# A change to a kernel

A Trainium2 kernel in raw Bass. Each change is traced through the code before it is run; then its result is given, and at the end why.

## The inputs

From the reference program:

~~~python
kernel_name = 'mk_xattn_ffn_d4_seqx_r4_4601e8'
~~~

The reference program's inputs, by name, type and shape:

~~~text
x: float32 [8, 512, 256]
ctx_1024: float32 [8, 512, 256]
mask_BxS2_if0: int32 [8, 512]
mask_Bx1x1xS2_bf1: bool [8, 1, 1, 512]
L0_xattn_Wk: float32 [256, 256]
L0_xattn_bk: float32 [256]
L0_xattn_Wv: float32 [256, 256]
L0_xattn_bv: float32 [256]
L0_xattn_Wq: float32 [256, 256]
L0_xattn_bq: float32 [256]
L0_xattn_Woff: float32 [80, 256]
L0_xattn_boff: float32 [80]
L0_xattn_Wo: float32 [256, 256]
L0_xattn_bo: float32 [256]
L0_ffn_router_w: float32 [256, 14]
L0_ffn_w1: float32 [14, 256, 512]
L0_ffn_b1: float32 [14, 512]
L0_ffn_w2: float32 [14, 512, 256]
L0_ffn_b2: float32 [14, 256]
L1_xattn_Wq: float32 [256, 256]
L1_xattn_bq: float32 [256]
L1_xattn_Wk: float32 [256, 256]
L1_xattn_bk: float32 [256]
L1_xattn_Wv: float32 [256, 256]
L1_xattn_bv: float32 [256]
L1_xattn_Wo: float32 [256, 256]
L1_xattn_bo: float32 [256]
L1_ffn_w1: float32 [1024, 256]
L1_ffn_b1: float32 [1024]
L1_ffn_w2: float32 [256, 1024]
L1_ffn_b2: float32 [256]
L2_xattn_W_Q: float32 [256, 1024]
L2_xattn_W_K: float32 [256, 1024]
L2_xattn_W_V: float32 [256, 1024]
L2_xattn_W_O: float32 [1024, 256]
L2_ffn_W_r: float32 [256, 256]
L2_ffn_W_k: float32 [256, 256]
L2_ffn_W_v: float32 [256, 256]
L2_ffn_mu_r: float32 [256]
L2_ffn_mu_k: float32 [256]
L3_xattn_Wq: float32 [256, 256]
L3_xattn_bq: float32 [256]
L3_xattn_Wk: float32 [256, 256]
L3_xattn_bk: float32 [256]
L3_xattn_Wv: float32 [256, 256]
L3_xattn_bv: float32 [256]
L3_xattn_Wo: float32 [256, 256]
L3_xattn_bo: float32 [256]
L3_ffn_g1: float32 [256]
L3_ffn_w_qkv: float32 [256, 768]
L3_ffn_w_o: float32 [256, 256]
L3_ffn_g2: float32 [256]
L3_ffn_w_router: float32 [256, 8]
L3_ffn_w1: float32 [8, 256, 512]
L3_ffn_w2: float32 [8, 512, 256]
~~~

## The kernel

This version passes the check below. Parts that the changes do not touch are left out, as marked.

~~~python
from contextlib import ExitStack
import concourse.bass as bass
from concourse import mybir
F32 = mybir.dt.float32
BF16 = mybir.dt.bfloat16
I32 = mybir.dt.int32
U32 = mybir.dt.uint32
ACT = mybir.ActivationFunctionType
ALU = mybir.AluOpType
AX_X = mybir.AxisListType.X
P = 128
B, S, D = 8, 512, 256
QT = S // P
TILES = B * QT
DK = D // P
H = 16
SLOT = 32
LN_EPS = 1e-5
RMS_EPS = 1e-6
NEG = -1e30
# ... lines 21 to 26 stand in the diff
        self.nc, self.ctx, self.dram = nc, ctx, dram
        self.n = 0
        def sb(name, shape, dt=F32):
            return ctx.enter_context(nc.sbuf_tensor(name, shape, dt))
        self.x = sb("x_res", [P, TILES, D])
        self.nT = sb("normed_T", [P, DK, B * S])
# ... lines 33 to 39 stand in the diff
        self.stage_sems.append(self.nc.alloc_semaphore(name=f"{name}_{self.n}"))
        return self.stage_sems[-1]
    def end_stage(self):
        self.nc.clear_and_free_semaphores(self.stage_sems)
        self.nc.all_engine_barrier()
        self.stage_sems = []
# ... lines 46 to 60 stand in the diff
            pool.wait_ge(memset_done, 1)
            nc.gpsimd.affine_select(out=C.ident[:], in_=C.ones[:], compare_op=ALU.is_equal, fill=0.0, base=0,
                                    pattern=[[-1, P]], channel_multiplier=1).then_inc(made, 1)
    C.end_stage()
def norm_stage(nc, C, keep=None, gain=None, layer=True, src=None):
    src = C.x if src is None else src
    uid = C.n
    with ExitStack() as ctx:
        def sb(name, shape, dt=F32):
            return ctx.enter_context(nc.sbuf_tensor(f"{name}_{uid}", shape, dt))
# ... lines 71 to 77 left out
        turned = [ctx.enter_context(nc.psum_tensor(f"turned{i}_{uid}", [P, S], F32)) for i in range(2 * DK)]
        gain_loaded, var_ready, std_ready = C.sem("gain_loaded"), C.sem("var_ready"), C.sem("std_ready")
        normed_ready, turned_ready, copied = C.sem("normed_ready"), C.sem("turned_ready"), C.sem("copied")
        norms = int(layer) + int(gain is not None)
        with nc.Block() as block:
            if gain is not None:
                @block.sync
                def _(sp):
                    sp.dma_start(gain_row[:], gain.partition_broadcast(P)).then_inc(gain_loaded, 16)
# ... lines 87 to 136 left out
            def _(pe):
                with pe.Fori(0, B // 2) as pair:
                    for u in range(2):
                        b = pair * 2 + u
                        pe.wait_ge(normed_ready, b + 1)
                        pe.wait_ge(copied, pair * 2)
                        for k in range(DK):
                            for t in range(QT):
                                ins = nc.tensor.transpose(turned[2 * u + k][:, t * P:(t + 1) * P],
                                                          normed[:, u, t, k * P:(k + 1) * P], C.ident[:])
                        ins.then_inc(turned_ready, 1)
            @block.scalar
            def _(act):
                with act.Fori(0, B // 2) as pair:
                    for u in range(2):
                        b = pair * 2 + u
                        for n in range(norms):
                            rms = gain is not None and n == norms - 1
                            act.wait_ge(var_ready, b * norms + n + 1)
                            nc.scalar.activation(std[:, int(rms)], sq[:], ACT.Sqrt,
                                                 bias=C.eps[:, int(rms):int(rms) + 1]).then_inc(std_ready, 1)
                        act.wait_ge(turned_ready, b + 1)
                        for k in range(DK):
                            ins = nc.scalar.activation(C.nT[:, k, batch_cols(b)], turned[2 * u + k][:], ACT.Copy)
                        ins.then_inc(copied, 1)
# ... lines 162 to 166 left out
        def _(sp):
            sp.dma_start(C.dram["out"].rearrange("b (t p) d -> p (b t) d", p=P), C.x[:]).then_inc(stored, 16)
            sp.wait_ge(stored, 16)
def attention_stage(nc, C, w, hd, cross=True, causal=False, rope=False, biased=False, masked=False, res=None):
    res = C.x if res is None else res
    uid = C.n
    slot = max(hd, SLOT)
    HG = P // slot
    G = H // HG
    U = HG * QT
# ... lines 177 to 180 left out
    with ExitStack() as ctx:
        def sb(name, shape, dt=F32):
            return ctx.enter_context(nc.sbuf_tensor(f"{name}_{uid}", shape, dt))
        def psum(name, n):
            return [ctx.enter_context(nc.psum_tensor(f"{name}{i}_{uid}", [P, 512], F32)) for i in range(n)]
# ... lines 186 to 201 left out
        added = sb("added", [P, D])
# ... lines 203 to 215 left out
        weights, prepared = C.sem("weights"), C.sem("prepared")
# ... lines 217 to 219 left out
        turned, copied, summed = C.sem("turned"), C.sem("copied"), C.sem("summed")
        normalised, headsT_turned, headsT_copied = C.sem("normalised"), C.sem("headsT_turned"), C.sem("headsT_copied")
        out_ready, out_taken = C.sem("out_ready"), C.sem("out_taken")
# ... lines 223 to 237 left out
        with nc.Block() as block:
            @block.sync
            def _(sp):
                for to, of in loads:
                    sp.dma_start(to[:], of).then_inc(weights, 16)
            @block.gpsimd
            def _(pool):
                pool.wait_ge(weights, 16 * len(loads))
                with pool.Fori(0, B) as b:
                    pool.wait_ge(projected, b * G)
                    nc.gpsimd.tensor_copy(kv_chunk[:], kvT[:, :, batch_cols(b)]).then_inc(kv_staged, 1)
                    with pool.Fori(0, G // 2) as pair:
                        for u in range(2):
                            g = pair * 2 + u
                            pool.wait_ge(projected, b * G + pair * 2)
                            for m in names:
                                nc.gpsimd.tensor_copy(w_g[m][u][:], w_all[m][:, :, bass.ds(g * P, P)]) \
                                    .then_inc(w_staged, 1)
# ... lines 256 to 339 left out
            def _(act):
                act.wait_ge(prepared, 1)
                with act.Fori(0, B) as b:
                    with act.Fori(0, G // 2) as pair:
                        for u in range(2):
                            g = pair * 2 + u
                            n = b * G + g
                            if not rope:
                                act.wait_ge(projected, n + 1)
                                nc.scalar.activation(q[u][:], ps_proj[0][:], ACT.Identity, scale=scale,
                                                     bias=bq[:, bass.ds(g, 1)] if biased else 0.0)
                                nc.scalar.activation(k[u][:], ps_proj[1][:], ACT.Identity,
                                                     bias=bk[:, bass.ds(g, 1)] if biased else 0.0).then_inc(q_ready, 1)
                            for s in range(U):
# ... lines 354 to 357 left out
                                nc.scalar.activation(probs[s % 3][:, :cols], ps_s[s % 2][:, :cols], ACT.Exp,
                                                     bias=neg_max[:, s % 4:s % 4 + 1],
                                                     accum_out=sums[u][:, s:s + 1]).then_inc(exp_done, 1)
            @block.vector
            def _(dve):
# ... lines 363 to 369 left out
                with dve.Fori(0, B) as b:
                    with dve.Fori(0, G // 2) as pair:
                        for u in range(2):
# ... lines 373 to 410 left out
                            of = ps_o[u][:, :U * hd].rearrange("p (h t d) -> p t h d", h=HG, t=QT)
# ... lines 412 to 416 left out
                    for t in range(QT):
                        dve.wait_ge(out_ready, b * QT + t + 1)
                        x_tile = res[:, b * QT + t, :]
# ... lines 420 to 427 left out
def stage_tensors(nc, ctx, uid):
    def sb(name, shape, dt=F32):
        return ctx.enter_context(nc.sbuf_tensor(f"{name}_{uid}", shape, dt))
    def psum(name, n, dt=F32):
        return [ctx.enter_context(nc.psum_tensor(f"{name}{i}_{uid}", [P, 2048 // mybir.dt.size(dt)], dt)) for i in range(n)]
    return sb, psum
def channel_mix_stage(nc, C, w):
    with ExitStack() as ctx:
        sb, psum = stage_tensors(nc, ctx, C.n)
# ... lines 437 to 441 left out
        gate, gated = sb("gate", [P, 2, D]), sb("gated", [P, D])
        ps_k, ps_o = psum("ps_k", 2 * DK), psum("ps_rv", QT)
        weights, mixed_ready, k_ready = C.sem("weights"), C.sem("mixed_ready"), C.sem("k_ready")
        k_acted, out_ready, gate_ready, out_taken = C.sem("k_acted"), C.sem("out_ready"), C.sem("gate_ready"), C.sem("out_taken")
        with nc.Block() as block:
            @block.sync
            def _(sp):
                for to, of in ((wr, w["r"]), (wk, w["k"]), (wv, w["v"])):
                    sp.dma_start(to[:], of.rearrange("(c p) n -> p c n", p=P)).then_inc(weights, 16)
                sp.dma_start(mu[:], w["mu"]).then_inc(weights, 16)
# ... lines 452 to 509 left out
            def _(act):
                with act.Fori(0, B // 2) as pair:
                    for u in range(2):
                        b = pair * 2 + u
                        for t in range(QT):
                            act.wait_ge(out_ready, b * QT + t + 1)
                            if t >= 2:
                                act.wait_ge(out_taken, b * QT + t - 1)
                            else:
                                act.wait_ge(out_taken, b * QT)
                            nc.scalar.activation(gate[:, t % 2, :], ps_o[t][:, :D], ACT.Sigmoid).then_inc(gate_ready, 1)
    C.end_stage()
def router_stage(nc, C, w, experts, share, capacity=None, add=None):
    E, N = experts, TILES * experts
    BITS = 30
    with ExitStack() as ctx:
        sb, psum = stage_tensors(nc, ctx, C.n)
# ... lines 527 to 537 left out
            over = sb("over", [P, TILES, E])
            equal = sb("equal", [P, E, TILES])
            before, zeros = sb("before", [P, E, TILES]), sb("zeros", [P, TILES])
            lower = sb("lower", [P, P])
        ps_l, ps_t, ps_c, ps_e = psum("ps_logits", 2), psum("ps_turned", 2), psum("ps_counts", 1), psum("ps_equal", 2)
        weights, logitsT_ready, logitsT_copied = C.sem("weights"), C.sem("logitsT_ready"), C.sem("logitsT_copied")
        turned, taken, less_max, exp_ready = C.sem("turned"), C.sem("taken"), C.sem("less_max"), C.sem("exp_ready")
        counts_ready, counted, zeroed = C.sem("counts_ready"), C.sem("counted"), C.sem("zeroed")
# ... lines 546 to 554 left out
            def _(sp):
                for to, of in loads:
                    sp.dma_start(to[:], of).then_inc(weights, 16)
            @block.gpsimd
            def _(pool):
                nc.gpsimd.memset(logitsT[:], 0.0).then_inc(zeroed, 1)
            @block.scalar
            def _(act):
                act.wait_ge(zeroed, 1)
                with act.Fori(0, B // 2) as pair:
                    for u in range(2):
                        b = pair * 2 + u
                        act.wait_ge(logitsT_ready, b + 1)
                        nc.scalar.activation(logitsT[:E, u, :], ps_l[u][:E, :], ACT.Copy).then_inc(logitsT_copied, 1)
                act.wait_ge(less_max, 1)
                nc.scalar.activation(probs[:], probs[:], ACT.Exp).then_inc(exp_ready, 1)
# ... lines 571 to 686 left out
def experts_stage(nc, C, w1, w2, experts, share, func, b1=None, b2=None):
    E, FK = experts, FFN // P
    with ExitStack() as ctx:
        sb, psum = stage_tensors(nc, ctx, C.n)
# ... lines 691 to 696 left out
        ps_h, ps_y = psum("ps_hidden", FK), psum("ps_out", QT)
        loaded = [C.sem(f"expert_loaded{u}") for u in range(2)]
        hid_ready, hid_acted, out_ready, out_taken = C.sem("hid_ready"), C.sem("hid_acted"), C.sem("out_ready"), C.sem("out_taken")
# ... lines 700 to 702 left out
            def _(sp):
                with sp.Fori(0, E // 2) as pair:
                    for u in range(2):
                        e = pair * 2 + u
                        sp.wait_ge(out_taken, pair * (2 * B * QT))
                        sp.dma_start(w1_e[u][:], w1[e].rearrange("(c p) f -> p c f", p=P)).then_inc(loaded[u], 16)
                        sp.dma_start(w2_e[u][:], w2[e].rearrange("(c p) n -> p c n", p=P)).then_inc(loaded[u], 16)
                        if b1 is not None:
                            sp.dma_start(b1_e[u][:], b1[e]).then_inc(loaded[u], 16)
                            sp.dma_start(b2_e[u][:], b2[e].partition_broadcast(P)).then_inc(loaded[u], 16)
# ... lines 713 to 738 left out
            def _(act):
                with act.Fori(0, E // 2) as epair:
                    for u in range(2):
                        e = epair * 2 + u
                        with act.Fori(0, B // 2) as bpair:
                            for v in range(2):
                                m = e * B + bpair * 2 + v
                                for f in range(FK):
                                    act.wait_ge(hid_ready, m * FK + f + 1)
                                    act.wait_ge(out_ready, (e * B + bpair * 2) * QT)
                                    nc.scalar.activation(hid[v][:, f, :], ps_h[f][:], func,
                                                         bias=b1_e[u][:, f:f + 1] if b1 is not None else 0.0) \
                                        .then_inc(hid_acted, 1)
# ... lines 752 to 770 left out
def quantised_stage(nc, C, w):
    F = 1024
    FK = F // P
    with ExitStack() as ctx:
        sb, psum = stage_tensors(nc, ctx, C.n)
# ... lines 776 to 780 left out
        b1, b2 = sb("b1", [P, FK]), sb("b2", [P, DK])
# ... lines 782 to 789 left out
        rows = sb("scale_and_bias_rows", [P, 2, D])
# ... lines 791 to 799 left out
        ps_h, ps_o = psum("ps_hidden", 4), psum("ps_out", 2)
        loaded, w_ready, w_turned, w_copied = C.sem("loaded"), C.sem("w_ready"), C.sem("w_turned"), C.sem("w_copied")
        top_ready, top_reduced, n_scaled = C.sem("top_ready"), C.sem("top_reduced"), C.sem("in_scale_ready")
        relu_ready, n_ready = C.sem("relu_ready"), C.sem("n_ready")
        hid_ready, hid_maxed, diag_ready, rows_ready = C.sem("hid_ready"), C.sem("hid_maxed"), C.sem("diag_ready"), C.sem("rows_ready")
        scales_ready, hid2_ready, relu2_ready = C.sem("scales_ready"), C.sem("hid2_ready"), C.sem("relu2_ready")
        hq_ready, out_ready, out_taken = C.sem("hq_ready"), C.sem("out_ready"), C.sem("out_taken")
# ... lines 807 to 822 left out
            def _(sp):
                sp.dma_start(w1[:], w["w1"].rearrange("(c p) d -> p c d", p=P)).then_inc(loaded, 16)
                sp.dma_start(w2[:], w["w2"].rearrange("(c p) f -> p c f", p=P)).then_inc(loaded, 16)
                sp.dma_start(b1[:], w["b1"]).then_inc(loaded, 16)
                sp.dma_start(b2[:], w["b2"]).then_inc(loaded, 16)
            @block.gpsimd
            def _(pool):
                for i in range(2):
                    pool.wait_ge(top_ready, i + 1)
                    nc.gpsimd.partition_all_reduce(top_all[:, i:i + 1], top[:], P, bass.bass_isa.ReduceOp.max) \
                        .then_inc(top_reduced, 1)
# ... lines 834 to 993 left out
def deformable_stage(nc, C, w):
    HD, ROWS = D // H, S + 1
    N = H * NK
    HALF = H // 2
    NH = HALF * NK
    PAIR = 4 * HD
    with ExitStack() as ctx:
        sb, psum = stage_tensors(nc, ctx, C.n)
        table = [nc.dram_tensor(f"kv_table{u}", [H * ROWS, PAIR], F32, kind="Internal").ap() for u in range(2)]
# ... lines 1003 to 1014 left out
        pos, whole, over = sb("pos", [P, QT, N]), sb("whole", [P, QT, N]), sb("over", [P, QT, N])
# ... lines 1016 to 1023 left out
        zeros = sb("zeros", [H, PAIR])
        heads, headsT = sb("heads_out", [P, QT, D]), sb("heads_out_T", [P, DK, S])
        added = sb("added", [P, D])
        ps_kv, ps_q, ps_qT = psum("ps_kv", 2), psum("ps_q", 2), psum("ps_qT", 2)
        ps_off, ps_o = psum("ps_off", 1), psum("ps_out", 1)
        loaded, zeroed, staged = C.sem("loaded"), C.sem("zeroed"), C.sem("staged")
# ... lines 1030 to 1040 left out
        out_ready, out_taken = C.sem("out_ready"), C.sem("out_taken")
# ... lines 1042 to 1270 left out
def stacked_attention_stage(nc, C, w, cross=True, causal=False, rope=False, biased=False, masked=False, res=None):
    res = C.x if res is None else res
    uid = C.n
    HD = D // H
    HH, HQ = H // DK, H // DK // 2
    U = HQ * QT
    BLOCKS = {"q": ((0, 0, 3, True), (3, 1, 2, True), (5, 2, 1, True)),
              "k": ((0, 0, 3, False), (3, 0, 2, False), (5, 0, 1, False))}
    MAX_PARTS = 2
    MAX_ROW = 6 * HD + int(masked)
    ROWS = MAX_ROW + MAX_PARTS
# ... lines 1282 to 1286 left out
    with ExitStack() as ctx:
        sb, psum = stage_tensors(nc, ctx, uid)
# ... lines 1289 to 1297 left out
        parts_dram = {m: [nc.dram_tensor(f"{m}_parts_dram{c}_{uid}", [3, HD, HH, S], BF16, kind="Internal").ap()
# ... lines 1299 to 1305 left out
        added = sb("added", [P, D])
        if rope:
            cos, sin = sb("cos", [P, S]), sb("sin", [P, S])
            turn = sb("turn", [P, S])
# ... lines 1310 to 1320 left out
        weights, prepared, cleared = C.sem("weights"), C.sem("prepared"), C.sem("cleared")
# ... lines 1322 to 1330 left out
        summed, copied = C.sem("summed"), C.sem("copied")
        outs_turned, normalised = C.sem("outs_turned"), C.sem("normalised")
        turned, headsT_ready, out_ready = C.sem("turned"), C.sem("headsT_ready"), C.sem("out_ready")
# ... lines 1334 to 1350 left out
        def steps(eng, project, values, quad, output):
# ... lines 1352 to 1356 left out
            def batch(b, last):
                more = 0 if last else 1
# ... lines 1359 to 1373 left out
        with nc.Block() as block:
            @block.sync
            def _(sp):
# ... lines 1377 to 1394 left out
                def stack_quad(b, g, writes):
                    c, x = g // 2, g % 2
                    own = slice(x * HQ, (x + 1) * HQ)
                    sp.wait_ge(written[c], writes)
                    for m in "qk":
                        for row, part, n, over in BLOCKS[m]:
                            rows = stack[m][c][row * HD:(row + n) * HD, own, :]
                            of = parts_dram[m][c][part:part + n if not over else part + 1, :, own, :] \
                                .rearrange("i d h t -> i d (h t)")
                            if over:
                                of = of.broadcast_to([n, HD, HQ * S])
# ... lines 1406 to 1448 left out
            def _(pe):
# ... lines 1450 to 1508 left out
                def sums(b, g, i):
                    c, m = g // 2, b * 4 + g
                    if i == 0:
                        pe.wait_ge(copied, m)
# ... lines 1513 to 1519 left out
                def turn_outputs(b, g):
                    m = b * 4 + g
                    pe.wait_ge(copied, m + 1)
# ... lines 1523 to 1527 left out
                def quad(now, ahead):
# ... lines 1529 to 1537 left out
                    if ahead is not None:
# ... lines 1539 to 1543 left out
                        nc.tensor.transpose(ps_m[:, :P], neg_max[ahead[1] % 2][:], C.ident[:]).then_inc(max_turned, 1)
                    if now is not None:
                        sums(*now, QT - 1)
                def output(b, at0, at1):
                    taken = (taken0, taken1)
                    turn_outputs(b, 3)
                    for c in range(DK):
# ... lines 1551 to 1555 left out
                        ins.then_inc(turned, 1)
                    for t in range(QT):
# ... lines 1558 to 1562 left out
                        ins.then_inc(out_ready, 1)
# ... lines 1564 to 1566 left out
            def _(act):
                act.wait_ge(prepared, 1)
                act.sem_inc(exp_done, 1)
                def project(b, c, at0, at1):
                    n = b * DK + c
                    for i, (m, ready, by, bank, taken) in enumerate((("q", q_projected, scale, 0, taken0),
# ... lines 1573 to 1577 left out
                        if rope:
                            act.wait_ge(roped, 2 * n + i + 1)
                            nc.scalar.activation(parts[m][:, 0, :], full[m][:], ACT.Copy).then_inc(full_ready, 1)
# ... lines 1581 to 1586 left out
                def copy_outputs(b, g):
                    act.wait_ge(summed, (b * 4 + g + 1) * QT + 1)
                    act.wait_ge(outs_turned, b * 4 + g)
                    nc.scalar.activation(outs[:], ps_o[:], ACT.Copy).then_inc(copied, 1)
# ... lines 1591 to 1604 left out
                def output(b, at0, at1):
                    copy_outputs(b, 3)
                    for c in range(DK):
                        act.wait_ge(turned, b * DK + c + 1)
                        nc.scalar.activation(headsT[:, c, :], ps_p[c][:], ACT.Copy).then_inc((taken0, taken1)[c], 1)
# ... lines 1610 to 1613 left out
            def _(dve):
                dve.wait_ge(weights, 16 * len(loads))
# ... lines 1616 to 1630 left out
                dve.sem_inc(maxed, 1)
                def project(b, c, at0, at1):
                    if rope:
                        n = b * DK + c
                        for i, (m, ready, by) in enumerate((("q", q_projected, scale), ("k", k_projected, 1.0))):
# ... lines 1636 to 1642 left out
                            nc.vector.tensor_tensor(full[m][:], full[m][:], turn[:], ALU.add).then_inc(roped, 1)
                            dve.drain()
                def values(b, c, at0):
                    dve.wait_ge(v_projected, b * DK + c + 1)
                    of = ps_p[0][:].rearrange("p (t h d) -> p t h d", t=QT, h=HH)
                    if biased:
                        by = bv[:, c * P:(c + 1) * P].rearrange("p (h d) -> p h d", h=HH).unsqueeze(1) \
                            .broadcast_to([P, QT, HH, HD])
                        nc.vector.tensor_tensor(v[c][:, :, :, :HD], of, by, ALU.add).then_inc(v_ready, 1)
                    else:
                        nc.vector.tensor_copy(v[c][:, :, :, :HD], of).then_inc(v_ready, 1)
                    dve.drain().then_inc(taken0, 1)
                def normalise(b, g):
                    dve.wait_ge(outs_turned, b * 4 + g + 1)
                    of = ps_m[:].rearrange("p (t h w) -> p t h w", h=HQ, t=QT)
# ... lines 1658 to 1662 left out
                def quad(now, ahead):
                    if now is not None and now[1] and ahead is None:
                        normalise(now[0], now[1] - 1)
                    if ahead is not None:
                        b, g = ahead
                        m, x = b * 4 + g, g % 2
                        for h in range(HQ):
                            for t in range(QT):
                                dve.wait_ge(scored, m * U + h * QT + t + 1)
                                nc.vector.tensor_reduce(neg_max[x][:, h * QT + t:h * QT + t + 1],
                                                        ps_s[t % 2][:, :keys(t)], AX_X, ALU.max, negate=True).then_inc(maxed, 1)
# ... lines 1674 to 1679 left out
                        nc.vector.tensor_tensor(max_parts[x][:, 1, :], ps_m[:U, :P], max_parts[x][:, 0, :], ALU.subtract)
                        dve.drain().then_inc(max_split, 1)
                def output(b, at0, at1):
                    normalise(b, 3)
                    for t in range(QT):
                        dve.wait_ge(out_ready, b * QT + t + 1)
                        x_tile = res[:, b * QT + t, :]
                        taken = (taken0, taken1)[t % 2]
                        if biased:
                            nc.vector.tensor_tensor(added[:], ps_p[t % 2][:, :D], bo[:], ALU.add).then_inc(taken, 1)
                            dve.drain()
                            nc.vector.tensor_tensor(x_tile, x_tile, added[:], ALU.add)
                            dve.drain()
                        else:
# ... lines 1694 to 1699 stand in the diff
        share = ctx.enter_context(nc.sbuf_tensor("share", [P, TILES, E0], F32))
        share0, share3 = share, share[:, :, :E3]
        y = C.ctxT[:].rearrange("p c (t d) -> p (c t) d", d=D)
        def cross(l, hd, **more):
            norm_stage(nc, C)
            w = {n: d[f"{l}_w{n}"] for n in "qkvo"}
            if more.get("biased"):
                w.update({n: d[f"{l}_{n}"] for n in ("bq", "bk", "bv", "bo")})
            if more.get("masked"):
                w["mask"] = d["mask"]
            if hd == 16:
                stacked_attention_stage(nc, C, w, **more)
            else:
                attention_stage(nc, C, w, hd, **more)
# ... lines 1714 to 1720 stand in the diff
        def ffn2():
            norm_stage(nc, C)
            channel_mix_stage(nc, C, dict(r=d["L2_wr"], k=d["L2_wk2"], v=d["L2_wv2"], mu=d["L2_mu"]))
        def ffn3():
            norm_stage(nc, C, keep=y, gain=d["L3_g1"])
            stacked_attention_stage(nc, C, {n: d[f"L3f_{n}"] for n in ("q", "k", "q_swap", "k_swap", "v", "o", "cos", "sin", "future")},
                                    cross=False, causal=True, rope=True, res=y)
# ... lines 1728 to 1734 stand in the diff
                "wkv", "bkv", "wq", "bq", "bq_col", "woff", "boff", "shift", "wo", "bo", "mask", "row")})),
            "L0f": ffn0,
            "L1x": lambda: cross("L1", 16, biased=True),
            "L1f": ffn1,
            "L2x": lambda: cross("L2", 64),
# ... lines 1740 to 1746 left out
def lay_out(a):
    import numpy as np
    o = {"x": a["x"], "ctx_T": a["ctx_1024"].reshape(B * S, D).T}
    for l in ("L1", "L3"):
# ... lines 1751 to 1754 left out
        o[f"{l}_bq"], o[f"{l}_bk"] = (a[f"{l}_xattn_b{n}"].reshape(DK, P).T for n in "qk")
# ... lines 1756 to 1758 left out
    o["mask"] = a["mask_Bx1x1xS2_bf1"].reshape(1, B * S).view(np.uint8)
    o["L0_wkv"] = np.concatenate([a[f"L0_xattn_W{n}"].T.reshape(D, H, 16) for n in "kv"], axis=2).reshape(D, 2 * D)
    o["L0_bkv"] = np.concatenate([a[f"L0_xattn_b{n}"].reshape(H, 16) for n in "kv"], axis=1).reshape(2 * D)
    o["L0_wq"], o["L0_bq"] = a["L0_xattn_Wq"].T, a["L0_xattn_bq"]
    o["L0_bq_col"] = a["L0_xattn_bq"].reshape(DK, P).T
    o["L0_woff"], o["L0_boff"] = a["L0_xattn_Woff"].T, a["L0_xattn_boff"]
    o["L0_wo"], o["L0_bo"] = a["L0_xattn_Wo"].T, a["L0_xattn_bo"]
    o["L0_mask"] = a["mask_BxS2_if0"].reshape(B, QT, P).transpose(2, 0, 1)
# ... lines 1767 to 1774 stand in the diff
    o["L2_mu"] = np.stack([a[f"L2_ffn_mu_{n}"].reshape(DK, P).T for n in "rk"], axis=1)
    o["L3_g1"], o["L3_g2"] = a["L3_ffn_g1"], a["L3_ffn_g2"]
    q, k, v = np.split(a["L3_ffn_w_qkv"], 3, axis=1)
# ... lines 1778 to 1784 stand in the diff
    pair = feature // 2
    sign = np.where(feature % 2 == 0, -1.0, 1.0)[:, None]
    o["L3f_cos"] = (np.cos(angle).T[pair]).astype(np.float32)
    o["L3f_sin"] = (np.sin(angle).T[pair] * sign).astype(np.float32)
    later = np.triu(np.ones((P, P)), 1)
    o["L3f_future"] = (np.stack([later, later.T], axis=1) * NEG).astype(np.float32)
    o["lower"] = np.triu(np.ones((P, P), np.float32), 1)
    o["first0"], o["first3"] = np.arange(E0, 0, -1, dtype=np.float32), np.arange(E3, 0, -1, dtype=np.float32)
    return {k: np.ascontiguousarray(v) for k, v in o.items()}
def kernel(**inputs):
    import numpy as np
# ... lines 1796 to 1798 left out
    arrays = {f"in_{k}": v for k, v in lay_out({k: np.asarray(v) for k, v in inputs.items()}).items()}
    d = {k[3:]: nc.dram_tensor(k, v.shape, mybir.dt.from_np(v.dtype), kind="ExternalInput").ap() for k, v in arrays.items()}
# ... lines 1801 to 1803 left out
~~~

## The check

Each version is built for the chip and then run in the instruction-level simulator with its race detector on. The run must end, and the outputs must be finite and agree with the reference within bounds. A version can fail by a data race, a semaphore race, a deadlock, NaN or inf, wrong values, a read of memory that it has not written, or a refusal by the build. The simulator fills memory that was never written with NaN and refuses most reads of bytes that still belong to an earlier tile. The race detector takes semaphore waits and drains, with what follows from them, as order. Queue order serves between TensorE's matmuls and transposes, except in the row-tile case below; on another engine it does not order a compute instruction's write after an earlier compute instruction's read, whatever the distance. It also counts as data races, when nothing orders them, two engines on one PSUM bank and 32-partition quadrant, reads included; two matmuls from different row tiles of one tiling mode into one bank and quadrant; and two Pool instructions in which different Q7 cores both read or both write the same 16 partitions, the cores being counted from each operand's start partition. A wait on an engine's compute instruction covers its earlier compute instructions. Most reads of SBUF or PSUM bytes last written under another tensor's name are refused, padding included.

## Change 1, to the kernel above

~~~diff
--- before.py
+++ after.py
@@ -21,6 +21,7 @@
 ROUND = 1.5 * 2.0 ** 23
 NK = 5
 E0, E3, FFN = 14, 8, 512
+SLOTS0, SLOT_ROWS = 30, 30 * 2 * P
 CAP = 320
 class Core:
     def __init__(self, nc, ctx, dram):
@@ -33,7 +34,10 @@
         self.ctxT = sb("ctx_T", [P, DK, B * S])
         self.ident = sb("ident", [P, P])
         self.ones = sb("ones", [P, P])
+        self.zeros = sb("zeros", [P, D])
         self.eps = sb("eps", [P, 2])
+        self.sorted = nc.dram_tensor("sorted_tokens", [SLOT_ROWS + P, D], F32, kind="Internal").ap()
+        self.sorted_zeroed = nc.alloc_semaphore(name="sorted_zeroed")
         self.stage_sems = []
     def sem(self, name):
         self.n += 1
@@ -46,15 +50,20 @@
 def batch_cols(b):
     return bass.ds(b * S, S)
 def load_stage(nc, C):
+    zeros_made = C.sem("zeros_made")
     loaded, made, memset_done = C.sem("loaded"), C.sem("made"), C.sem("memset")
     with nc.Block() as block:
         @block.sync
         def _(sp):
+            sp.wait_ge(zeros_made, 1)
+            sp.dma_start(C.sorted.rearrange("(n p) d -> p n d", p=P),
+                         C.zeros[:].unsqueeze(1).broadcast_to([P, SLOT_ROWS // P + 1, D])).then_inc(C.sorted_zeroed, 16)
             sp.dma_start(C.x[:], C.dram["x"].rearrange("b (t p) d -> p (b t) d", p=P)).then_inc(loaded, 16)
             sp.dma_start(C.ctxT[:], C.dram["ctx_T"].rearrange("(k p) t -> p k t", p=P)).then_inc(loaded, 16)
             sp.wait_ge(loaded, 32)
         @block.gpsimd
         def _(pool):
+            nc.gpsimd.memset(C.zeros[:], 0.0).then_inc(zeros_made, 1)
             nc.gpsimd.memset(C.ones[:], 1.0).then_inc(memset_done, 1)
             nc.gpsimd.memset(C.eps[:, 0:1], LN_EPS).then_inc(made, 1)
             nc.gpsimd.memset(C.eps[:, 1:2], RMS_EPS).then_inc(made, 1)
@@ -1694,6 +1703,303 @@
                             nc.vector.tensor_tensor(x_tile, x_tile, ps_p[t % 2][:, :D], ALU.add).then_inc(taken, 1)
                 steps(dve, project, values, quad, output)
     C.end_stage()
+def sparse_experts_stage(nc, C, weights, experts, share, func, R, SLOTS, picks, lower, b2=None):
+    E, FK = experts, FFN // P
+    N = TILES * E
+    R_ROWS = R * P
+    ROWS = SLOTS * R_ROWS
+    W1, W2 = DK * FFN, FK * D
+    WIDTH = W1 + W2 + (FK if b2 is not None else 0)
+    with ExitStack() as ctx:
+        sb, psum = stage_tensors(nc, ctx, C.n)
+        results = nc.dram_tensor(f"expert_results_{C.n}", [ROWS, D], F32, kind="Internal").ap()
+        below = sb("below", [P, P])
+        marks, marks_pos = sb("marks", [P, E, TILES]), sb("marks_pos", [P, E, TILES])
+        same = sb("same", [P, E, TILES])
+        zeros = sb("zeros", [P, TILES])
+        number, slots, ends, base = sb("number", [P, E]), sb("slots", [P, E]), sb("ends", [P, E]), sb("base", [P, E])
+        row_of = sb("row_of", [P, picks, TILES])
+        gate = sb("gate", [P, picks, TILES])
+        spare = sb("spare", [P, picks, TILES])
+        to_row, from_row = sb("to_row", [P, picks, TILES], U32), sb("from_row", [P, picks, TILES], U32)
+        idx = [sb(f"idx{u}", [P, picks, QT], U32) for u in range(2)]
+        w_idx = [sb(f"w_idx{u}", [P, 2], U32) for u in range(2)]
+        partition, slot_no = sb("partition", [P, 1]), sb("slot_no", [P, SLOTS])
+        passed, expert_of = sb("passed", [P, SLOTS, E]), sb("expert_of", [P, SLOTS])
+        w_row, b2_row = sb("w_row", [P, SLOTS], U32), sb("b2_row", [P, SLOTS], U32)
+        chunk = [sb(f"chunk{u}", [P, DK, S]) for u in range(2)]
+        rows = [sb(f"rows{u}", [P, QT, D]) for u in range(2)]
+        w_e = [sb(f"expert_weights{u}", [P, WIDTH]) for u in range(2)]
+        b2_e = [sb(f"b2_{u}", [P, D]) for u in range(2)] if b2 is not None else None
+        slot_in, slot_T = [sb(f"slot_in{u}", [P, R, D]) for u in range(2)], [sb(f"slot_T{u}", [P, DK, R_ROWS]) for u in range(2)]
+        hidden = [sb(f"hidden{u}", [P, FK, R_ROWS]) for u in range(2)]
+        slot_out = [sb(f"slot_out{u}", [P, R, D]) for u in range(2)]
+        result = [sb(f"result{u}", [P, QT, picks, D]) for u in range(2)]
+        ps_x, ps_h, ps_y = psum("ps_turned", 2), psum("ps_hidden", FK), psum("ps_out", 2)
+        loaded, numbered = C.sem("loaded"), C.sem("numbered")
+        marked, counted, placed = C.sem("marked"), C.sem("counted"), C.sem("placed")
+        turned, copied, idx_ready = C.sem("turned"), C.sem("copied"), C.sem("idx_ready")
+        scattered = [C.sem(f"scattered{u}") for u in range(2)]
+        chunk_ready = C.sem("chunk_ready")
+        begun = C.sem("begun")
+        w_got, in_got, out_stored = ([C.sem(f"{n}{u}") for u in range(2)] for n in ("weights_got", "slot_loaded", "slot_stored"))
+        in_turned, in_copied, hid_ready, hid_acted = C.sem("in_turned"), C.sem("in_copied"), C.sem("hid_ready"), C.sem("hid_acted")
+        out_ready, out_taken = C.sem("out_ready"), C.sem("out_taken")
+        added = C.sem("added")
+        result_got = [C.sem(f"result_got{u}") for u in range(2)]
+        PER_W = 16 * (2 if b2 is not None else 1)
+        HALF_SLOTS = SLOTS // 2
+        def col(a, n):
+            return a[:].unsqueeze(2).broadcast_to([P, E, n])
+        with nc.Block() as block:
+            @block.sync
+            def _(sp):
+                sp.dma_start(below[:], lower).then_inc(loaded, 16)
+                for u in range(2):
+                    sp.wait_ge(scattered[u], B // 2 * 16 * QT * picks)
+                def load(s, u):
+                    sp.dma_start(slot_in[u][:], C.sorted[bass.ds(s * R_ROWS, R_ROWS), :].rearrange("(r p) d -> p r d", p=P)) \
+                        .then_inc(in_got[u], 16)
+                def store(s, u):
+                    sp.wait_ge(out_taken, (s + 1) * R)
+                    sp.dma_start(results[bass.ds(s * R_ROWS, R_ROWS), :].rearrange("(r p) d -> p r d", p=P), slot_out[u][:]) \
+                        .then_inc(out_stored[u], 16)
+                load(0, 0)
+                load(1, 1)
+                with sp.Fori(0, HALF_SLOTS - 1) as pair:
+                    for u in range(2):
+                        store(pair * 2 + u, u)
+                        sp.wait_ge(in_turned, pair * 2 + (u + 1))
+                        load(pair * 2 + (u + 2), u)
+                store(SLOTS - 2, 0)
+                store(SLOTS - 1, 1)
+            @block.gpsimd
+            def _(pool):
+                nc.gpsimd.iota(partition[:], [[0, 1]], base=0, channel_multiplier=1,
+                               allow_small_or_imprecise_dtypes=True).then_inc(numbered, 1)
+                nc.gpsimd.iota(slot_no[:], [[1, SLOTS]], base=0, channel_multiplier=0,
+                               allow_small_or_imprecise_dtypes=True).then_inc(numbered, 1)
+                pool.wait_ge(C.sorted_zeroed, 16)
+                with pool.Fori(0, B // 2) as pair:
+                    for u in range(2):
+                        b = pair * 2 + u
+                        pool.wait_ge(idx_ready, 1)
+                        pool.wait_ge(scattered[u], pair * (16 * QT * picks))
+                        nc.gpsimd.tensor_copy(idx[u][:], to_row[:, :, bass.ds(b * QT, QT)])
+                        pool.drain()
+                        pool.wait_ge(copied, (b + 1) * QT)
+                        pool.sem_inc(begun, 1)
+                        for t in range(QT):
+                            for k in range(picks):
+                                nc.gpsimd.indirect_dma_start(
+                                    C.sorted, bass.IndirectOffsetOnAxis(ap=idx[u][:, k, t:t + 1], axis=0),
+                                    rows[u][:, t, :], None).then_inc(scattered[u], 16)
+                def fetch(s, u):
+                    nc.gpsimd.tensor_copy(w_idx[u][:, 0:1], w_row[:, bass.ds(s, 1)])
+                    nc.gpsimd.tensor_copy(w_idx[u][:, 1:2], b2_row[:, bass.ds(s, 1)])
+                    pool.drain()
+                    nc.gpsimd.indirect_dma_start(w_e[u][:], None, weights,
+                                                 bass.IndirectOffsetOnAxis(ap=w_idx[u][:, 0:1], axis=0)).then_inc(w_got[u], 16)
+                    if b2 is not None:
+                        nc.gpsimd.indirect_dma_start(b2_e[u][:], None, b2,
+                                                     bass.IndirectOffsetOnAxis(ap=w_idx[u][:, 1:2], axis=0)).then_inc(w_got[u], 16)
+                fetch(0, 0)
+                fetch(1, 1)
+                with pool.Fori(0, HALF_SLOTS - 1) as pair:
+                    for u in range(2):
+                        pool.wait_ge(out_taken, (pair * 2 + (u + 1)) * R)
+                        pool.sem_inc(begun, 1)
+                        fetch(pair * 2 + (u + 2), u)
+                for u in range(2):
+                    pool.wait_ge(out_stored[u], HALF_SLOTS * 16)
+                with pool.Fori(0, B // 2) as pair:
+                    for u in range(2):
+                        b = pair * 2 + u
+                        pool.wait_ge(added, b)
+                        nc.gpsimd.tensor_copy(idx[u][:], from_row[:, :, bass.ds(b * QT, QT)])
+                        pool.drain()
+                        for t in range(QT):
+                            for k in range(picks):
+                                nc.gpsimd.indirect_dma_start(
+                                    result[u][:, t, k, :], None, results,
+                                    bass.IndirectOffsetOnAxis(ap=idx[u][:, k, t:t + 1], axis=0)).then_inc(result_got[u], 16)
+            @block.tensor
+            def _(pe):
+                pe.wait_ge(loaded, 16)
+                pe.wait_ge(marked, 1)
+                of = marks[:].rearrange("p e t -> p (e t)")
+                nc.tensor.matmul(ps_h[0][:, :N], below[:], of, start=True, stop=True)
+                nc.tensor.matmul(ps_h[1][:, :N], C.ones[:], of, start=True, stop=True).then_inc(counted, 1)
+                with pe.Fori(0, B // 2) as pair:
+                    for u in range(2):
+                        b = pair * 2 + u
+                        for t in range(QT):
+                            pe.wait_ge(chunk_ready, b + 1)
+                            pe.wait_ge(copied, b * QT + max(t - 1, 0))
+                            for c in range(DK):
+                                ins = nc.tensor.transpose(ps_x[t % 2][:, c * P:(c + 1) * P], chunk[u][:, c, t * P:(t + 1) * P],
+                                                          C.ident[:])
+                            ins.then_inc(turned, 1)
+                pe.wait_ge(copied, TILES)
+                pe.wait_ge(placed, 1)
+                def turn(s, u, n):
+                    pe.wait_ge(in_got[u], (n + 1) * 16)
+                    pe.wait_ge(in_copied, s * DK)
+                    for c in range(DK):
+                        for r in range(R):
+                            ins = nc.tensor.transpose(ps_x[c][:, r * P:(r + 1) * P], slot_in[u][:, r, c * P:(c + 1) * P], C.ident[:])
+                    ins.then_inc(in_turned, 1)
+                def slot(s, u, n, more):
+                    pe.wait_ge(w_got[u], (n + 1) * PER_W)
+                    pe.wait_ge(in_copied, (s + 1) * DK)
+                    pe.wait_ge(hid_acted, s * FK)
+                    for f in range(FK):
+                        for c in range(DK):
+                            ins = nc.tensor.matmul(ps_h[f][:, :R_ROWS], w_e[u][:, c * FFN + f * P:c * FFN + (f + 1) * P],
+                                                   slot_T[u][:, c, :], start=(c == 0), stop=(c == DK - 1))
+                        ins.then_inc(hid_ready, 1)
+                    if more:
+                        turn(s + 1, 1 - u, n + u)
+                    for r in range(R):
+                        pe.wait_ge(hid_acted, (s + 1) * FK)
+                        pe.wait_ge(out_taken, s * R + (r - 1 if u else max(r - 1, 0)))
+                        for f in range(FK):
+                            ins = nc.tensor.matmul(ps_y[(u * R + r) % 2][:, :D], hidden[u][:, f, r * P:(r + 1) * P],
+                                                   w_e[u][:, W1 + f * D:W1 + (f + 1) * D], start=(f == 0), stop=(f == FK - 1))
+                        ins.then_inc(out_ready, 1)
+                turn(0, 0, 0)
+                with pe.Fori(0, HALF_SLOTS - 1) as pair:
+                    slot(pair * 2, 0, pair, True)
+                    slot(pair * 2 + 1, 1, pair, True)
+                slot(SLOTS - 2, 0, HALF_SLOTS - 1, True)
+                slot(SLOTS - 1, 1, HALF_SLOTS - 1, False)
+            @block.scalar
+            def _(act):
+                with act.Fori(0, B // 2) as pair:
+                    for u in range(2):
+                        b = pair * 2 + u
+                        act.wait_ge(scattered[u], pair * (16 * QT * picks))
+                        for t in range(QT):
+                            act.wait_ge(turned, b * QT + t + 1)
+                            nc.scalar.activation(rows[u][:, t, :], ps_x[t % 2][:, :D], ACT.Copy).then_inc(copied, 1)
+                def copy_in(s, u):
+                    act.wait_ge(in_turned, s + 1)
+                    for c in range(DK):
+                        nc.scalar.activation(slot_T[u][:, c, :], ps_x[c][:, :R_ROWS], ACT.Copy).then_inc(in_copied, 1)
+                def slot(s, u, n, more):
+                    act.wait_ge(w_got[u], (n + 1) * PER_W)
+                    act.wait_ge(out_ready, n * (2 * R))
+                    for f in range(FK):
+                        act.wait_ge(hid_ready, s * FK + f + 1)
+                        nc.scalar.activation(hidden[u][:, f, :], ps_h[f][:, :R_ROWS], func,
+                                             bias=w_e[u][:, W1 + W2 + f:W1 + W2 + f + 1] if b2 is not None else 0.0) \
+                            .then_inc(hid_acted, 1)
+                    if more:
+                        copy_in(s + 1, 1 - u)
+                copy_in(0, 0)
+                with act.Fori(0, HALF_SLOTS - 1) as pair:
+                    slot(pair * 2, 0, pair, True)
+                    slot(pair * 2 + 1, 1, pair, True)
+                slot(SLOTS - 2, 0, HALF_SLOTS - 1, True)
+                slot(SLOTS - 1, 1, HALF_SLOTS - 1, False)
+            @block.vector
+            def _(dve):
+                nc.vector.tensor_scalar(marks[:].rearrange("p e t -> p t e"), share[:], 0.0, None, ALU.is_gt)
+                nc.vector.memset(zeros[:], 0.0)
+                dve.drain().then_inc(marked, 1)
+                dve.wait_ge(counted, 1)
+                totals = ps_h[1][:, :N].rearrange("p (e t) -> p e t", e=E)
+                nc.vector.memset(marks_pos[:, :, 0:1], 0.0)
+                for e in range(E):
+                    nc.vector.tensor_tensor_scan(marks_pos[:, e, 1:], totals[:, e, :TILES - 1], zeros[:, :TILES - 1],
+                                                 0.0, ALU.add, ALU.add)
+                dve.drain()
+                nc.vector.tensor_tensor(number[:], marks_pos[:, :, TILES - 1], totals[:, :, TILES - 1], ALU.add)
+                dve.drain()
+                nc.vector.tensor_tensor(marks_pos[:], marks_pos[:], ps_h[0][:, :N].rearrange("p (e t) -> p e t", e=E), ALU.add)
+                dve.drain().then_inc(placed, 1)
+                nc.vector.tensor_scalar(slots[:], number[:], (R_ROWS - 1) / 2, 1.0 / R_ROWS, ALU.add, ALU.mult)
+                dve.drain()
+                nc.vector.tensor_scalar(slots[:], slots[:], ROUND, -ROUND, ALU.add, ALU.add)
+                dve.drain()
+                nc.vector.tensor_tensor_scan(ends[:], slots[:], zeros[:, :E], 0.0, ALU.add, ALU.add)
+                dve.drain()
+                nc.vector.tensor_tensor(base[:], ends[:], slots[:], ALU.subtract)
+                dve.drain()
+                nc.vector.tensor_scalar(base[:], base[:], float(R_ROWS), 1.0, ALU.mult, ALU.add)
+                dve.drain()
+                nc.vector.tensor_tensor(marks_pos[:], marks_pos[:], col(base, TILES), ALU.add)
+                dve.drain()
+                nc.vector.tensor_tensor(marks_pos[:], marks_pos[:], marks[:], ALU.mult)
+                dve.drain()
+                for k in range(picks):
+                    nc.vector.tensor_reduce(row_of[:, k, :], marks_pos[:].rearrange("p e t -> p t e"), AX_X, ALU.max)
+                    dve.drain()
+                    nc.vector.tensor_tensor(same[:], marks_pos[:], row_of[:, k, :].unsqueeze(1).broadcast_to([P, E, TILES]),
+                                            ALU.is_equal)
+                    dve.drain()
+                    nc.vector.tensor_tensor(marks[:], same[:], share[:].rearrange("p t e -> p e t"), ALU.mult)
+                    if k < picks - 1:
+                        dve.drain()
+                        nc.vector.tensor_tensor(same[:], same[:], marks_pos[:], ALU.mult)
+                    dve.drain()
+                    nc.vector.tensor_reduce(gate[:, k, :], marks[:].rearrange("p e t -> p t e"), AX_X, ALU.add)
+                    if k < picks - 1:
+                        nc.vector.tensor_tensor(marks_pos[:], marks_pos[:], same[:], ALU.subtract)
+                    dve.drain()
+                dve.wait_ge(numbered, 2)
+                nc.vector.tensor_scalar(spare[:], row_of[:], 0.0, None, ALU.is_equal)
+                nc.vector.tensor_scalar(base[:, 0:1], partition[:], float(ROWS + 1), None, ALU.add)
+                dve.drain()
+                nc.vector.tensor_scalar(spare[:], spare[:], base[:, 0:1], -1.0, ALU.mult, ALU.add)
+                dve.drain()
+                nc.vector.tensor_tensor(to_row[:], row_of[:], spare[:], ALU.add)
+                nc.vector.tensor_scalar(from_row[:], row_of[:], -1.0, 0.0, ALU.add, ALU.max)
+                nc.vector.tensor_tensor(passed[:], ends[:].unsqueeze(1).broadcast_to([P, SLOTS, E]),
+                                        slot_no[:].unsqueeze(2).broadcast_to([P, SLOTS, E]), ALU.is_le)
+                dve.drain()
+                nc.vector.tensor_reduce(expert_of[:], passed[:], AX_X, ALU.add)
+                dve.drain()
+                nc.vector.tensor_scalar(expert_of[:], expert_of[:], float(E - 1), None, ALU.min)
+                dve.drain()
+                nc.vector.tensor_copy(b2_row[:], expert_of[:])
+                nc.vector.tensor_scalar(w_row[:], expert_of[:], float(P), partition[:], ALU.mult, ALU.add)
+                dve.drain()
+                dve.drain()
+                dve.sem_inc(idx_ready, 1)
+                with dve.Fori(0, B // 2) as pair:
+                    for u in range(2):
+                        b = pair * 2 + u
+                        dve.wait_ge(turned, pair * (2 * QT))
+                        nc.vector.tensor_copy(chunk[u][:], C.nT[:, :, batch_cols(b)]).then_inc(chunk_ready, 1)
+                dve.sem_inc(added, 1)
+                def slot(s, u, n):
+                    for r in range(R):
+                        dve.wait_ge(out_ready, s * R + r + 1)
+                        if r == 0 and not (isinstance(n, int) and n == 0):
+                            dve.wait_ge(out_stored[u], n * 16)
+                        if b2 is not None:
+                            nc.vector.tensor_tensor(slot_out[u][:, r, :], ps_y[(u * R + r) % 2][:, :D], b2_e[u][:], ALU.add).then_inc(out_taken, 1)
+                        else:
+                            nc.vector.tensor_copy(slot_out[u][:, r, :], ps_y[(u * R + r) % 2][:, :D]).then_inc(out_taken, 1)
+                with dve.Fori(0, HALF_SLOTS - 1) as pair:
+                    slot(pair * 2, 0, pair)
+                    slot(pair * 2 + 1, 1, pair)
+                slot(SLOTS - 2, 0, HALF_SLOTS - 1)
+                slot(SLOTS - 1, 1, HALF_SLOTS - 1)
+                with dve.Fori(0, B // 2) as pair:
+                    for u in range(2):
+                        b = pair * 2 + u
+                        dve.wait_ge(result_got[u], (pair + 1) * (16 * QT * picks))
+                        for k in range(picks):
+                            for t in range(QT):
+                                x_tile = C.x[:, b * QT + t, :]
+                                nc.vector.scalar_tensor_tensor(out=x_tile, in0=result[u][:, t, k, :],
+                                                               scalar=gate[:, k, bass.ds(b * QT + t, 1)], in1=x_tile,
+                                                               op0=ALU.mult, op1=ALU.add)
+                            dve.drain()
+                        dve.sem_inc(added, 1)
+    C.end_stage()
 def build(nc, d, stages=None):
     with ExitStack() as ctx:
         C = Core(nc, ctx, d)
@@ -1714,7 +2020,7 @@
         def ffn0():
             norm_stage(nc, C)
             router_stage(nc, C, dict(router=d["L0_router"], first=d["first0"]), E0, share0)
-            experts_stage(nc, C, d["L0_w1"], d["L0_w2"], E0, share0, ACT.Gelu, d["L0_b1"], d["L0_b2"])
+            sparse_experts_stage(nc, C, d["L0_experts"], E0, share0, ACT.Gelu, 2, SLOTS0, 1, d["lower"], d["L0_b2"])
         def ffn1():
             norm_stage(nc, C)
             quantised_stage(nc, C, dict(w1=d["L1_w1"], w2=d["L1_w2"], b1=d["L1_b1"], b2=d["L1_b2"]))
@@ -1728,7 +2034,7 @@
             norm_stage(nc, C, gain=d["L3_g2"], layer=False, src=y)
             router_stage(nc, C, dict(router=d["L3_router"], first=d["first3"], lower=d["lower"]), E3, share3,
                          capacity=CAP, add=y)
-            experts_stage(nc, C, d["L3_w1"], d["L3_w2"], E3, share3, ACT.Relu)
+            sparse_experts_stage(nc, C, d["L3_experts"], E3, share3, ACT.Relu, 3, E3, 2, d["lower"])
         load_stage(nc, C)
         steps = {
             "L0x": lambda: (norm_stage(nc, C), deformable_stage(nc, C, {n: d[f"L0_{n}"] for n in (
@@ -1767,8 +2073,11 @@
     o["L0_shift"] = np.tile(np.arange(-NK // 2, NK + -NK // 2, dtype=np.float32), H)
     o["L0_row"] = (np.repeat(np.arange(H), NK) * (S + 1) + 1).astype(np.float32)
     o["L0_router"], o["L3_router"] = a["L0_ffn_router_w"], a["L3_ffn_w_router"]
-    o["L0_w1"], o["L0_w2"], o["L0_b2"] = a["L0_ffn_w1"], a["L0_ffn_w2"], a["L0_ffn_b2"]
-    o["L0_b1"] = a["L0_ffn_b1"].reshape(E0, FFN // P, P).transpose(0, 2, 1)
+    def by_partition(w):
+        return w.reshape(w.shape[0], -1, P, w.shape[-1]).transpose(0, 2, 1, 3).reshape(w.shape[0] * P, -1)
+    o["L0_experts"] = np.concatenate([by_partition(a["L0_ffn_w1"]), by_partition(a["L0_ffn_w2"]),
+                                      by_partition(a["L0_ffn_b1"][:, :, None])], axis=1)
+    o["L0_b2"] = a["L0_ffn_b2"]
     o["L1_w1"], o["L1_w2"] = a["L1_ffn_w1"], a["L1_ffn_w2"]
     o["L1_b1"], o["L1_b2"] = a["L1_ffn_b1"].reshape(-1, P).T, a["L1_ffn_b2"].reshape(-1, P).T
     o["L2_wr"], o["L2_wk2"], o["L2_wv2"] = (a[f"L2_ffn_W_{n}"].T for n in "rkv")
@@ -1778,7 +2087,7 @@
     swap = np.arange(D) ^ 1
     o["L3f_q"], o["L3f_k"], o["L3f_q_swap"], o["L3f_k_swap"] = q, k, q[:, swap], k[:, swap]
     o["L3f_v"], o["L3f_o"] = v, a["L3_ffn_w_o"]
-    o["L3_w1"], o["L3_w2"] = a["L3_ffn_w1"], a["L3_ffn_w2"]
+    o["L3_experts"] = np.concatenate([by_partition(a["L3_ffn_w1"]), by_partition(a["L3_ffn_w2"])], axis=1)
     theta = np.float32(10000.0) ** (np.float32(-2.0) * (np.arange(8, dtype=np.float32) / np.float32(16)))
     angle = (np.arange(S, dtype=np.float32)[:, None] * theta[None, :]).astype(np.float32)
     feature = np.arange(P) % 16
~~~

### Trace

1. The hunks, in order.
- `SLOTS0, SLOT_ROWS = 30, 7680`.
- `Core` gains `zeros` [P,256], DRAM `sorted` [7808,256] and the semaphore `sorted_zeroed`.
- `load_stage` fills `C.zeros` on Pool and broadcasts it to `C.sorted`.
- `sparse_experts_stage` is new: token numbering on DVE, scatter to `C.sorted`, per-slot expert matmuls, stores to `results`, gather, weighted add to `C.x`. PSUM holds 2+4+2 banks.
- `ffn0` calls it with R=2, 30 slots, 1 pick; `ffn3` with R=3, 8 slots, 2 picks.
- `lay_out` packs the expert weights by partition.

2. Initialisation. Pool's memset increments `zeros_made`, and SP waits for 1 before the DMA reads `C.zeros`. 7808/128 = 61 = `SLOT_ROWS // P + 1`. Pool executes `pool.wait_ge(C.sorted_zeroed, 16)` before any scatter. That semaphore is not in `stage_sems`, so it stays at 16 for the second use. Closed.

3. Packed weights. `by_partition(w1)` gives row e*128+p with columns (c, f), 2*512 = 1024 = W1. w2 gives 4*256 = 1024 = W2. The bias gives 4 columns, so WIDTH is 2052. `w_row` = expert*128 + partition. The reads `c * FFN + f * P` and `W1 + f * D` match. Closed.

4. Token staging. PE on batch 0 waits `chunk_ready` 1. Transposes t=0,1,2,3 wait `copied` 0,0,1,2, so transpose 2 into bank 0 follows copy 0. At b=2 DVE waits `turned` 8 before rewriting `chunk[0]`. ACT waits `scattered[0]` 64*picks before rewriting `rows[0]`, and Pool waits the same before rewriting `idx[0]`. At b=6 the value is 192*picks. Each wait asks for every DMA issued so far on that semaphore, so no partial count can satisfy it. SP's final total is 4*64*picks. These waits hold.

5. Slot pipeline. Slot 0 needs `w_got[0]` 32 (16 without b2), then `in_copied` 2. ACT writes `hidden[u]` after `out_ready >= n*2R`. For R=3, n=1, that is 6, which covers slots 0 and 1. For slot 3 (u=1) its earlier reader is slot 1, also covered. `ps_y[(u * R + r) % 2]` for R=3 runs 0,1,0,1,0,1. Output 3 waits `out_taken` 2, which covers output 1 on the same bank. `ps_h` is protected by `hid_acted >= s*FK`. The count matmuls use ps_h[0] and ps_h[1], and PE waits `placed` before reusing them, after DVE's drain. Closed.

6. Could SP, PE and DVE deadlock? `load(2,0)` needs `out_taken` R and `in_turned` 1. PE turns slot 2 inside slot 1, after slot 0's outputs. DVE's slot 2 needs `out_stored[0]` 16, from store(0), issued before load(2). The last slots are outside the loop, and slot 29 (or 7) has `more=False`. No cycle.

7. Weight and result reuse. Pool's `fetch(2,0)` waits `out_taken` R, after PE, ACT and DVE have used slot 0's weights. In the gather, Pool waits `added` 0,1,2,...; the initial `sem_inc` makes b=2 need batch 0's increment, so `result[0]` is free. DVE waits the full count for each buffer. Closed.

8. Operand and space check. N is 448 for L0 and 256 for L3; R_ROWS is 384 at most, under 512 fp32. The scan has one PSUM input. Pool touches no PSUM. The new stage takes roughly 70 KiB beside about 100 KiB of persistent tensors, far from the roughly 208 KiB usable. The omitted stages also see 1 KiB more. Legal as printed.

9. Slot numbering. `slots` rounds (n+127.5)/256: n=1 gives 0.502, to 1; n=256 gives 1.498, to 1. At most 16+13 = 29 slots are needed for one pick, under 30. For L3, with CAP 320 under 384, each expert has at most one slot. Rows of distinct marked pairs differ. Closed.

10. Unmarked picks. `spare` is ROWS+p for `row_of` 0, so `to_row` is ROWS+p, not depending on t. In L3, capacity allows at most 8*320 = 2560 pairs out of 8192 picks, so many `(t,k)` scatters name row 3072+p. The Trainium skill's DMA page says nothing orders two DMAs without a completion wait, and no wait stands between these scatters. The bytes are never read in L3, since loads stop at row 3072. This is an unordered write pair, harmless to values, and it counts as a race if the detector resolves indirect rows.

11. Does a missing second pick get gate 0? Take a token whose only marked expert is A, position 400 and share 0.6. At k=0 `row_of` is 400, `same` is 1 at A and the gate is 0.6. Then `same` becomes 400 at A, and `tensor_tensor(marks_pos[:], marks_pos[:], same[:], ALU.subtract)` leaves A at 0.

12. At k=1 all `marks_pos` are 0, so `row_of` is 0. `same = (marks_pos == 0)` is 1 for every expert, A included. `marks` is `same * share`, where `share` is the unchanged input, so the second gate is again 0.6. `from_row` is max(0-1, 0) = 0. The final loop therefore adds 0.6 * results row 0, a different token's expert output. A token with no mark gets gate 0 because its share is zero everywhere; a token with two marks is correct. For L0 there is one pick, so nothing happens.

13. Do singly marked tokens occur? The eight experts hold at most 320 marks each among 4096 tokens. Keeping exactly zero or two for every token would need the experts' capacity selections to coincide, which independent router scores do not give. The router lines are left out, so the exact number is unknown, but many singles are expected.

14. Forecast. Step 12 adds a finite wrong vector to every singly marked token in L3, on every schedule. Step 10's overlapping scatters are the competing fault, depending on how indirect rows are tracked. The waits elsewhere hold. Wrong values are the most likely failure.

Verdict before the run: it gives wrong values (chance of passing: 22 in 100).

### Result

The version failed with a data race.

~~~text
RaceCondition: Single-core race (core 0)
WRITE(sorted_tokens) without proper synchronization with prior op WRITE(sorted_tokens) that updates scattered0_294 to 16, but this WRITE only waited on scattered0_294 >= 0 since its last clear or decrement (983 increments before that are not counted). Both are SDMA packets (numbered per (queue, engine) ring, over the whole run, in the order their producers registered them): prior is packet #2684 on SWDGE queue 0 (qPoolDynamic) engine 0; current is packet #2685 on SWDGE queue 0 (qPoolDynamic) engine 0: same ring (engine 0), but no packet from #2684 up to (not including) #2685 carries DMB or WB, [cut]
Prior Instruction I-16410 :  PL DMACopy out=[dt.float32@sorted_tokens_set:[[256, 7808], [1, 256]]] in=[dt.float32@rows0_285_set:[[1024, 128], [1, 256]], dt.uint32@idx0_285_set:[[8, 128], [1, 1]], R[Pool_last_index_16408]] queue=qPoolDynamic mode=Copy oob_is_err=True cce_op=AluOpType.bypass single_packet=False ant_dge_precooked=False  update:S[scattered0_294]+=16
Current Instruction I-16413 :  PL DMACopy out=[dt.float32@sorted_tokens_set:[[256, 7808], [1, 256]]] in=[dt.float32@rows0_285_set:[[1024, 128], [1, 256]], dt.uint32@idx0_285_set+4:[[8, 128], [1, 1]], R[Pool_last_index_16411]] queue=qPoolDynamic mode=Copy oob_is_err=True cce_op=AluOpType.bypass single_packet=False ant_dge_precooked=False  update:S[scattered0_294]+=16
~~~

## Trying a fix

Step 10 found it: `idx0_285_set` and `idx0_285_set+4` are picks 0 and 1 of one tile in L3, packets #2684 and #2685 write one spare row, and the wait counts 0 on `scattered0_294`. Each scatter needs its own spare rows. Step 12's repeated gate is mended too.

~~~diff
--- before.py
+++ after.py
@@ -37,5 +37,5 @@
         self.zeros = sb("zeros", [P, D])
         self.eps = sb("eps", [P, 2])
-        self.sorted = nc.dram_tensor("sorted_tokens", [SLOT_ROWS + P, D], F32, kind="Internal").ap()
+        self.sorted = nc.dram_tensor("sorted_tokens", [SLOT_ROWS + TILES * P, D], F32, kind="Internal").ap()
         self.sorted_zeroed = nc.alloc_semaphore(name="sorted_zeroed")
         self.stage_sems = []
@@ -58,5 +58,5 @@
             sp.wait_ge(zeros_made, 1)
             sp.dma_start(C.sorted.rearrange("(n p) d -> p n d", p=P),
-                         C.zeros[:].unsqueeze(1).broadcast_to([P, SLOT_ROWS // P + 1, D])).then_inc(C.sorted_zeroed, 16)
+                         C.zeros[:].unsqueeze(1).broadcast_to([P, SLOT_ROWS // P + TILES, D])).then_inc(C.sorted_zeroed, 16)
             sp.dma_start(C.x[:], C.dram["x"].rearrange("b (t p) d -> p (b t) d", p=P)).then_inc(loaded, 16)
             sp.dma_start(C.ctxT[:], C.dram["ctx_T"].rearrange("(k p) t -> p k t", p=P)).then_inc(loaded, 16)
@@ -1722,4 +1722,5 @@
         gate = sb("gate", [P, picks, TILES])
         spare = sb("spare", [P, picks, TILES])
+        spare_no = sb("spare_no", [P, picks * TILES])
         to_row, from_row = sb("to_row", [P, picks, TILES], U32), sb("from_row", [P, picks, TILES], U32)
         idx = [sb(f"idx{u}", [P, picks, QT], U32) for u in range(2)]
@@ -1778,4 +1779,6 @@
                 nc.gpsimd.iota(partition[:], [[0, 1]], base=0, channel_multiplier=1,
                                allow_small_or_imprecise_dtypes=True).then_inc(numbered, 1)
+                nc.gpsimd.iota(spare_no[:], [[P, picks * TILES]], base=ROWS + 1, channel_multiplier=1,
+                               allow_small_or_imprecise_dtypes=True).then_inc(numbered, 1)
                 nc.gpsimd.iota(slot_no[:], [[1, SLOTS]], base=0, channel_multiplier=0,
                                allow_small_or_imprecise_dtypes=True).then_inc(numbered, 1)
@@ -1948,9 +1951,14 @@
                         nc.vector.tensor_tensor(marks_pos[:], marks_pos[:], same[:], ALU.subtract)
                     dve.drain()
-                dve.wait_ge(numbered, 2)
+                dve.wait_ge(numbered, 3)
+                nc.vector.tensor_scalar(spare[:], row_of[:], 0.0, None, ALU.is_gt)
+                dve.drain()
+                nc.vector.tensor_tensor(gate[:], gate[:], spare[:], ALU.mult)
+                dve.drain()
                 nc.vector.tensor_scalar(spare[:], row_of[:], 0.0, None, ALU.is_equal)
-                nc.vector.tensor_scalar(base[:, 0:1], partition[:], float(ROWS + 1), None, ALU.add)
-                dve.drain()
-                nc.vector.tensor_scalar(spare[:], spare[:], base[:, 0:1], -1.0, ALU.mult, ALU.add)
+                dve.drain()
+                nc.vector.tensor_tensor(spare[:], spare[:], spare_no[:].rearrange("p (k t) -> p k t", k=picks), ALU.mult)
+                dve.drain()
+                nc.vector.tensor_scalar(spare[:], spare[:], -1.0, None, ALU.add)
                 dve.drain()
                 nc.vector.tensor_tensor(to_row[:], row_of[:], spare[:], ALU.add)
~~~

Spare rows become ROWS + p + 128*(k*TILES + t), distinct for every unmarked pick. L3 ends at 3072 + 8192 = 11264 and L0 at 7680 + 4096 = 11776, the new size of `sorted`; 92 blocks zero it. `numbered` now reaches 3. Multiplying `gate` by `row_of > 0` removes the repeated share. The new tile takes at most 256 bytes per partition. A second fault in the L3 gather, or the nonzero `iota` base, remains the risk. Chance of passing: 82 in 100.

The patched version passed the check.

The pass confirms that with a separate spare row for every unmarked pick the race is gone; it was not run on a chip. The patch cures the fault and leaves the scatters free to overlap. It gives up space: `sorted` grows from 7808 to 11776 rows, and 92 blocks are zeroed instead of 61. The message names no row; that the clash lay in the spare rows is borne out by the pass, since the patch moves no other row that a scatter writes. The `gate` product was not tested alone.

## Why change 1 failed

Writes of different DMAs to the same bytes, with no drain between them as here, need a completion wait between them, even on one ring; the Trainium skill's DMA page orders them only through the semaphore. Without that wait their rows must differ. Capacity leaves at least 4096 - 2560 = 1536 tokens of `ffn3` with no mark, and each sends both picks to 3072 + p. Before the change no printed line scattered tokens, so this pair did not exist. On a chip the clash would likely be harmless: `load` reads only rows below 3072 in this stage, so only the checker objects to it.

The trace in hindsight. Step 10 found the clashing scatters, then made the race conditional: "counts as a race if the detector resolves indirect rows". Step 14 ranked it below the wrong values. The check as stated fails a version by a data race and makes no exception for bytes that nothing reads, and step 10's own count leaves at least 5632 spare writes for 128 rows. The scatters of `ffn3` also run before any output is compared, so the race is met first.

Steps 11 and 12 hold by the code. The patched version does not have this fault, because it multiplies `gate` by `row_of > 0`. The wrong output itself was not run.

Step 8's "roughly 70 KiB" fits the `ffn0` call; `ffn3`, with R=3 and 2 picks, needs about 83 KiB, still under the limit.

To carry over. When indirect scatters park unused picks in a dump row, check that the row differs for every scatter that can be in flight together; this check reports two unordered writes even where nothing reads the bytes. Such a race is met before a wrong value in an output.
